# A change to a kernel

A Trainium2 kernel in raw Bass. Each change is traced through the code before it is run; then its result is given, and at the end why.

## The inputs

From the reference program:

~~~python
kernel_name = 'mk_xattn_seq_d1_seqx_r2_9019f8'
~~~

The reference program's inputs, by name, type and shape:

~~~text
x: float32 [8, 1024, 1024]
ctx_2048: float32 [8, 64, 1024]
mask_BxS2_bf1: bool [8, 64]
L0_xattn_Wq: float32 [1024, 1024]
L0_xattn_Wk: float32 [1024, 1024]
L0_xattn_Wv: float32 [1024, 1024]
L0_xattn_Wo: float32 [1024, 1024]
L0_xattn_ln_gamma: float32 [1024]
L0_xattn_ln_beta: float32 [1024]
L0_xattn_gate: float32 [1]
~~~

## The kernel

This version passes the check below. Parts that the changes do not touch are left out, as marked.

~~~python
from contextlib import ExitStack
import concourse.bass as bass
from concourse import mybir
ALU = mybir.AluOpType
ACT = mybir.ActivationFunctionType
AX = mybir.AxisListType
F32 = mybir.dt.float32
F32R = mybir.dt.float32r
U8 = mybir.dt.uint8
P = 128
EPS = 1e-5
HEAD = 64
def xattn_kernel(nc, x, x_t, ctx_x, mask, wq_t, wk_t, wv_t, wo_t, gamma, beta, gate, out):
    rows, D = x.shape
    B, S = mask.shape
    T = rows // B
    TB = 512
    NBLK = T // TB
    NC = D // P
    UNITS = NBLK * NC
    TILES = T // P
    TPB = TB // P
    CT = B * S // P
    G = NC // 2
    GROUPS = TPB * 2
    WSLOTS = 4
    SCORES_LAG, TRANSPOSE_LAG, VALUES_LAG, STORE_LAG = 1, 2, 3, 4
    assert NBLK == 2 and NC == 8 and CT == 4 and B * S == TB
    k_scr = nc.dram_tensor("k_scratch", [P, NC, B * S], F32, kind="Internal").ap()
    vhi_scr = nc.dram_tensor("v_hi_scratch", [B * S, D], F32, kind="Internal").ap()
    vlo_scr = nc.dram_tensor("v_lo_scratch", [B * S, D], F32, kind="Internal").ap()
    ot_scr = nc.dram_tensor("o_t_scratch", [B * D, T], F32, kind="Internal").ap()
    with ExitStack() as ctx:
        def sb(name, shape, dt=F32):
            return ctx.enter_context(nc.sbuf_tensor(name, shape, dt))
        def sem(name):
            return ctx.enter_context(nc.semaphore(name))
        def sems(name, n):
            return [sem(f"{name}{i}") for i in range(n)]
        banks = ctx.enter_context(nc.psum_tensor("banks", [P, 8, 512], F32))
        w_hi = sb("w_hi", [P, NC, D], F32R)
        w_lo = sb("w_lo", [P, NC, D], F32R)
        act_in = sb("act_in", [P, NC, TB])
        act_hi = sb("act_hi", [P, 2, NC, TB], F32R)
        act_lo = sb("act_lo", [P, 2, NC, TB], F32R)
        w_stage = sb("w_stage", [P, WSLOTS, D])
        k_diag = sb("k_diag", [P, NC, P])
# ... lines 48 to 60 left out
        tanh_gate = sb("tanh_gate", [P, 1])
# ... lines 62 to 77 left out
        res = [probs[:, 0:2, :], probs[:, 2:4, :], q_t[:, :, :], o_t[:, :, :]]
        consts_in = sem("consts_in")
# ... lines 80 to 83 left out
        gate_ready = sem("gate_ready")
        ctx_in = sems("ctx_in", CT)
# ... lines 86 to 97 left out
        qo_lo_made = sem("qo_lo_made")
# ... lines 99 to 107 left out
        act_loaded = sems("act_loaded", NC)
        act_hi_made = sem("act_hi_made")
        act_lo_made = sem("act_lo_made")
        q_done = sem("q_done")
        q_copied = sem("q_copied")
        scores_done = sem("scores_done")
        masked = sem("masked")
# ... lines 115 to 120 left out
        p_transposed = sem("p_transposed")
        p_hi_made = sem("p_hi_made")
        p_lo_made = sem("p_lo_made")
        o_done = sem("o_done")
        o_copied = sem("o_copied")
        o_stored = sems("o_stored", 2)
        res_in = sems("res_in", 4)
        out_done = sem("out_done")
        out_added = sem("out_added")
        out_stored = sems("out_stored", 4)
        def wait(eng, s, value):
            if not isinstance(value, int) or value > 0:
                eng.wait_ge(s, value)
        def steps(b, lags):
            for j in range(UNITS):
                for stage, lag in lags:
                    ju = j - lag
                    if ju >= 0:
                        stage(b, ju)
                    elif not isinstance(b, int) or b > 0:
                        stage(b - 1, ju + UNITS)
        def all_batches(eng, lags, between=lambda j: None):
            steps(0, lags)
            with eng.Fori(1, B - 1) as b:
                steps(b, lags)
            steps(B - 1, lags)
            for j in range(max(lag for _, lag in lags)):
                for stage, lag in lags:
                    if j < lag:
                        stage(B - 1, j - lag + UNITS)
                between(j)
        WO_CHUNKS = {0: range(0, 3), 1: range(3, 6), 2: range(6, NC)}
        def weight_chunk(w):
            c = w % NC
            return (wk_t, wv_t, wq_t, wo_t)[w // NC][c * P:(c + 1) * P, :]
        def split_target(w):
            if NC <= w < 2 * NC:
                return ring_hi[:, w % WSLOTS, :], ring_lo[:, w % WSLOTS, :]
            return w_hi[:, w % NC, :], w_lo[:, w % NC, :]
        block = ctx.enter_context(nc.Block())
        @block.sync
        def _(sp):
            def load_weight(w):
                if w - WSLOTS >= 2 * NC:
                    sp.wait_ge(qo_lo_made, w - WSLOTS - 2 * NC + 1)
                else:
                    wait(sp, kv_lo_made, w - WSLOTS + 1)
                sp.dma_start(w_stage[:, w % WSLOTS, :], weight_chunk(w)).then_inc(w_in[w % WSLOTS], 16)
            def load_act(b, blk, c, src):
                sp.dma_start(act_in[:, c, :], src[bass.ds(b * D + c * P, P), blk * TB:(blk + 1) * TB]
                             ).then_inc(act_loaded[c], 16)
            def load_k(b, q):
                for h in range(2):
# ... lines 174 to 176 left out
            def load_v(b, q):
                for h in range(2):
                    r = slice(h * HEAD, (h + 1) * HEAD)
                    for diag, scr in ((v_diag_hi, vhi_scr), (v_diag_lo, vlo_scr)):
                        src = scr[bass.ds(b * S, S), 2 * q * P:(2 * q + 2) * P].rearrange(
                            "s (g e) -> s g e", g=2)[:, :, r]
                        sp.dma_start(diag[r, 2 * q:2 * q + 2, r].bitcast(F32), src).then_inc(v_in[q], 16)
# ... lines 184 to 204 left out
            def load_second_block(chunks):
                for c in chunks:
                    sp.wait_ge(act_lo_made, c + 1)
                    load_act(0, 1, c, x_t)
            load_second_block(range(0, NC // 2))
            for i in range(2 * CT):
                sp.wait_ge(v_lo_copied, i + 1)
                r, cols = slice(i // 2 * P, (i // 2 + 1) * P), slice(i % 2 * 512, (i % 2 + 1) * 512)
                sp.dma_start(vhi_scr[r, cols], v_out_hi[i]).then_inc(v_stored[i], 16)
                sp.dma_start(vlo_scr[r, cols], v_out_lo[i]).then_inc(v_stored[i], 16)
            load_second_block(range(NC // 2, NC))
            for s in v_stored:
# ... lines 217 to 219 left out
            for w in range(24, 24 + WSLOTS):
                load_weight(w)
            def store_o(b, j):
                u = b * UNITS + j
                sp.wait_ge(o_copied, u + 1)
                sp.dma_start(ot_scr[bass.ds(b * D + j % NC * P, P), j // NC * TB:(j // NC + 1) * TB],
                             o_t[:, j % 2, :]).then_inc(o_stored[j % 2], 16)
            def load_next_kv(b, j):
                if j < NC or j % 2 == 0 or (isinstance(b, int) and b == B - 1):
                    return
                sp.wait_ge(o_done, b * UNITS + j + 1)
                load_k(b + 1, (j - NC) // 2)
                load_v(b + 1, (j - NC) // 2)
            def load_block_after_next(b, j):
                blk, c = j // NC, j % NC
                sp.wait_ge(act_lo_made, (b * NBLK + blk + 1) * NC + c + 1)
                if isinstance(b, int) and b == B - 1:
                    sp.wait_ge(o_stored[c % 2], 16 * ((blk * NC + c) // 2 + 1))
                    load_act(0, blk, c, ot_scr)
                else:
                    load_act(b + 1, blk, c, x_t)
            all_batches(sp, [(load_block_after_next, 0), (store_o, STORE_LAG), (load_next_kv, STORE_LAG)],
                        lambda j: [load_weight(w) for w in {0: (28, 29, 30), 1: (31,)}.get(j, ())])
            for s in o_stored:
                sp.wait_ge(s, 16 * B * UNITS // 2)
            def load_res(b, j):
                v = b * TILES + j
                if isinstance(b, int) and b == 0 and j < 4:
                    sp.wait_ge(p_transposed, B * UNITS)
                else:
                    sp.wait_ge(out_stored[j % 4], 16 * (b * (TILES // 4) + j // 4))
                sp.dma_start(res[j % 4], x[bass.ds(v * P, P), :].rearrange("p (a n) -> p a n", a=2)
                             ).then_inc(res_in[j % 4], 16)
            def load_out_block(b, j):
                blk = j // TPB
                if isinstance(b, int) and b == B - 1:
                    return
                for c in (2 * (j % TPB), 2 * (j % TPB) + 1):
                    sp.wait_ge(act_lo_made, ((B + b) * NBLK + blk + 1) * NC + c + 1)
                    load_act(b + 1, blk, c, ot_scr)
            def store_out(b, j):
                v = b * TILES + j
                sp.wait_ge(out_added, v + 1)
                sp.dma_start(out[bass.ds(v * P, P), :].rearrange("p (a n) -> p a n", a=2), res[j % 4]
                             ).then_inc(out_stored[j % 4], 16)
            def out_batch(b):
                last = isinstance(b, int) and b == B - 1
                for j in range(TILES):
                    if j + 2 < TILES:
                        load_res(b, j + 2)
                    elif not last:
                        load_res(b + 1, j + 2 - TILES)
                    load_out_block(b, j)
                    store_out(b, j)
            load_res(0, 0)
            load_res(0, 1)
            out_batch(0)
# ... lines 277 to 279 left out
            for s in out_stored:
                sp.wait_ge(s, 16 * B * TILES // 4)
        @block.gpsimd
        def _(pool):
            nc.gpsimd.memset(ident[:], 0.0).then_inc(ident_zero, 1)
            pool.wait_ge(ident_zero, 1)
            nc.gpsimd.affine_select(out=ident[:], in_=ident[:], compare_op=ALU.not_equal, fill=1.0, base=0,
                                    pattern=[[-1, P]], channel_multiplier=1).then_inc(ident_made, 1)
            nc.gpsimd.memset(neg_half[:], -0.5).then_inc(ident_zero, 1)
            pool.wait_ge(ident_zero, 2)
            for i in range(CT):
                pool.wait_ge(var_added, i + 1)
                nc.gpsimd.tensor_tensor(rstd[:, i:i + 1], var_eps[:, i:i + 1], neg_half[:], ALU.pow
                                        ).then_inc(rstd_made, 1)
            for w in range(2 * NC):
                if w == NC:
                    nc.gpsimd.memset(k_diag[:], 0.0).then_inc(diag_zeroed, 1)
                    nc.gpsimd.memset(v_diag_hi[:].bitcast(F32), 0.0).then_inc(diag_zeroed, 1)
                    nc.gpsimd.memset(v_diag_lo[:].bitcast(F32), 0.0).then_inc(diag_zeroed, 1)
                hi, lo = split_target(w)
                pool.wait_ge(w_hi_made, w + 1)
                nc.gpsimd.tensor_tensor(lo, w_stage[:, w % WSLOTS, :], hi.bitcast(F32), ALU.subtract
                                        ).then_inc(kv_lo_made, 1)
            def split_lo(n, par, c):
                pool.wait_ge(act_hi_made, n * NC + c + 1)
                nc.gpsimd.tensor_tensor(act_lo[:, par, c, :], act_in[:, c, :], act_hi[:, par, c, :].bitcast(F32),
                                        ALU.subtract).then_inc(act_lo_made, 1)
            for c in range(NC):
                split_lo(0, 0, c)
            def normalise(b, j):
                u = b * UNITS + j
                pr = probs[:, j % 4, :].rearrange("p (g s) -> p g s", s=S)
                rec = row_rec[:, j % 2, :].unsqueeze(2).to_broadcast([P, GROUPS, S])
                pool.wait_ge(rec_done, u + 1)
                nc.gpsimd.tensor_tensor(pr, pr, rec, ALU.mult).then_inc(probs_done, 1)
            def split_next(b, j):
                split_lo(b * NBLK + j // NC + 1, (j // NC + 1) % 2, j % NC)
            all_batches(pool, [(split_next, 0), (normalise, TRANSPOSE_LAG)])
            def out_batch(b):
                for j in range(TILES):
                    blk = j // TPB
                    if isinstance(b, int) and b == B - 1 and blk == 1:
                        continue
                    for c in (2 * (j % TPB), 2 * (j % TPB) + 1):
                        split_lo((B + b) * NBLK + blk + 1, (blk + 1) % 2, c)
            with pool.Fori(0, B - 1) as b:
                out_batch(b)
            out_batch(B - 1)
        @block.scalar
        def _(act):
            def split_weight_hi(w):
                act.wait_ge(w_in[w % WSLOTS], 16 * (w // WSLOTS + 1))
                if NC + WSLOTS <= w < 2 * NC:
                    act.wait_ge(wv_used, w - NC - WSLOTS + 1)
                elif w == 2 * NC:
                    act.wait_ge(k_done, 2)
                nc.scalar.copy(split_target(w)[0], w_stage[:, w % WSLOTS, :]).then_inc(w_hi_made, 1)
            def split_hi(n, par, c):
                nc.scalar.copy(act_hi[:, par, c, :], act_in[:, c, :]).then_inc(act_hi_made, 1)
# ... lines 339 to 359 left out
            def split_first_block(chunks):
                for c in chunks:
                    act.wait_ge(act_loaded[c], 16)
                    act.wait_ge(wv_used, 5 + c // 2)
                    split_hi(0, 0, c)
            def copy_v_hi(banks_):
                for i in banks_:
                    nc.scalar.copy(v_out_hi[i].bitcast(F32R), banks[:, i, :]).then_inc(v_hi_copied, 1)
            split_first_block(range(0, NC - 2))
            act.wait_ge(wv_used, NC)
            act.wait_ge(qo_lo_made, NC)
            copy_v_hi(range(0, 1))
            split_first_block(range(NC - 2, NC))
            copy_v_hi(range(1, 2 * CT))
            def copy_q(b, j):
                u = b * UNITS + j
                act.wait_ge(q_done, u + 1)
                wait(act, scores_done, u - 1)
                nc.scalar.copy(q_t[:, j % 2, :], banks[:, j % 2, :]).then_inc(q_copied, 1)
            def split_next(b, j):
                n = b * NBLK + j // NC
                act.wait_ge(act_loaded[j % NC], 16 * (n + 2))
                if j % NC == 0:
                    if isinstance(b, int) and b == 0 and j == 0:
                        act.wait_ge(wv_used, NC)
                    else:
                        act.wait_ge(q_done, n * NC)
                split_hi(n + 1, (j // NC + 1) % 2, j % NC)
            def exponential(b, j):
                u = b * UNITS + j
                act.wait_ge(shifted, u + 1)
                nc.scalar.activation(probs[:, j % 4, :], probs[:, j % 4, :], ACT.Exp).then_inc(exp_done, 1)
            def split_p_hi(b, j):
# ... lines 393 to 397 left out
                nc.scalar.copy(p_hi[:, j % 2, :], banks[:, 4 + j % 2, :]).then_inc(p_hi_made, 1)
            def copy_o(b, j):
                u = b * UNITS + j
                act.wait_ge(o_done, u + 1)
                wait(act, o_stored[j % 2], b * (16 * UNITS // 2) + 16 * (j // 2))
                if isinstance(b, int) and b == 0 and j < 2:
                    act.wait_ge(v_stored[4 + j], 32)
                nc.scalar.copy(o_t[:, j % 2, :], banks[:, 6 + j % 2, :]).then_inc(o_copied, 1)
            def split_wo_hi(j):
                act.wait_ge(q_done, B * UNITS)
                for c in WO_CHUNKS.get(j, ()):
                    split_weight_hi(3 * NC + c)
            all_batches(act, [(copy_q, 1), (split_p_hi, VALUES_LAG), (split_next, 0),
                              (copy_o, STORE_LAG), (exponential, SCORES_LAG)], split_wo_hi)
            def out_batch(b):
                for j in range(TILES):
                    blk = j // TPB
                    if isinstance(b, int) and b == B - 1 and blk == 1:
                        continue
                    n = (B + b) * NBLK + blk
                    for c in (2 * (j % TPB), 2 * (j % TPB) + 1):
                        act.wait_ge(act_loaded[c], 16 * (n + 2))
                        if c == 0:
                            if isinstance(b, int) and b == 0 and j == 0:
                                act.wait_ge(q_done, B * UNITS)
                            else:
                                act.wait_ge(out_done, (b * NBLK + blk) * TPB)
                        split_hi(n + 1, (blk + 1) % 2, c)
            out_batch(0)
            with act.Fori(1, B - 1) as b:
                out_batch(b)
            out_batch(B - 1)
        @block.vector
        def _(dve):
            def normalise_context(i):
                dve.wait_ge(rstd_made, i + 1)
                nc.vector.tensor_scalar(ctx_n[:, i, :], ctx_n[:, i, :], mean_var[:, i, 0:1], rstd[:, i:i + 1],
                                        ALU.subtract, ALU.mult).then_inc(normed, 1)
            for i in range(CT):
                dve.wait_ge(ctx_in[i], 16)
# ... lines 438 to 447 left out
            def split_weight_lo(w):
                hi, lo = split_target(w)
                dve.wait_ge(w_hi_made, w + 1)
                nc.vector.tensor_tensor(lo, w_stage[:, w % WSLOTS, :], hi.bitcast(F32), ALU.subtract
                                        ).then_inc(qo_lo_made, 1)
            dve.wait_ge(consts_in, 64)
            for c in range(NC):
                dve.wait_ge(a_transposed, c + 1)
                if c >= 2:
                    dve.wait_ge(a_lo_made, c - 1)
                nc.vector.tensor_scalar(q_t[:, c % 2, :], banks[:, 4 + c % 4, :], gamma_s[:, c:c + 1], beta_s[:, c:c + 1],
                                        ALU.mult, ALU.add).then_inc(a_scaled, 1)
                dve.wait_ge(a_hi_made, c + 1)
                nc.vector.tensor_tensor(a_lo[:, c, :], q_t[:, c % 2, :], a_hi[:, c, :].bitcast(F32), ALU.subtract
# ... lines 462 to 479 left out
            def grouped(j):
                return probs[:, j % 4, :].rearrange("p (g s) -> p g s", s=S)
# ... lines 482 to 504 left out
            def shift(b, j):
                u = b * UNITS + j
                dve.wait_ge(max_done, u + 1)
                top = neg_max[:, j % 2, :].unsqueeze(2).to_broadcast([P, GROUPS, S])
                nc.vector.tensor_tensor(grouped(j), grouped(j), top, ALU.add).then_inc(shifted, 1)
            all_batches(dve, [(sum_rows, TRANSPOSE_LAG), (split_p_lo, VALUES_LAG), (invert_sums, TRANSPOSE_LAG),
                              (mask_scores, SCORES_LAG), (row_max, SCORES_LAG), (shift, SCORES_LAG)],
                        lambda j: [split_weight_lo(3 * NC + c) for c in WO_CHUNKS[j]])
            def out_batch(b):
                for j in range(TILES):
                    v = b * TILES + j
                    if isinstance(b, int) and b == 0 and j == 0:
                        dve.wait_ge(gate_ready, 1)
                    dve.wait_ge(out_done, v + 1)
                    dve.wait_ge(res_in[j % 4], 16 * (b * (TILES // 4) + j // 4 + 1))
                    k = 2 * (j % 4)
                    nc.vector.scalar_tensor_tensor(out=res[j % 4], in0=banks[:, k:k + 2, :], scalar=tanh_gate[:, 0:1],
                                                   in1=res[j % 4], op0=ALU.mult, op1=ALU.add).then_inc(out_added, 1)
            out_batch(0)
            with dve.Fori(1, B - 1) as b:
                out_batch(b)
            out_batch(B - 1)
        @block.tensor
        def _(pe):
            def product(to, w_parts, m_parts, first, last):
                (wh, wl), (mh, ml) = w_parts, m_parts
                pe.matmul(to, wl, mh, start=first, stop=False)
                pe.matmul(to, wh, ml, start=False, stop=False)
                return pe.matmul(to, wh, mh, start=False, stop=last)
# ... lines 534 to 570 left out
            def q_part(b, j, chunks):
                u, blk, p = b * UNITS + j, j // NC, j % NC
                n = b * NBLK + blk
                if 0 in chunks:
                    wait(pe, q_copied, u - 1)
                    if isinstance(b, int) and b == 0 and j < 2:
                        pe.wait_ge(v_lo_copied, j + 1)
                    if isinstance(b, int) and b == 0 and j == 0:
                        pe.wait_ge(qo_lo_made, NC)
                for c in chunks:
                    if p == 0:
                        pe.wait_ge(act_lo_made, n * NC + c + 1)
                    cols = slice(p * P, (p + 1) * P)
                    m = product(banks[:, j % 2, :], (w_hi[:, c, cols], w_lo[:, c, cols]),
# ... lines 585 to 587 left out
            def q_first(b, j):
                q_part(b, j, range(0, NC // 2))
            def q_second(b, j):
                q_part(b, j, range(NC // 2, NC))
# ... lines 592 to 614 left out
            def values(b, j):
                u, p = b * UNITS + j, j % NC
                pe.wait_ge(p_lo_made, u + 1)
                wait(pe, o_copied, u - 1)
                if isinstance(b, int) and b == 0 and j < 2:
                    pe.wait_ge(v_lo_copied, 7 + j)
# ... lines 621 to 624 left out
            def out_tile(b, j, chunks):
                v, blk, t = b * TILES + j, j // TPB, j % TPB
                n = (B + b) * NBLK + blk
                if 0 in chunks:
                    if isinstance(b, int) and b == 0 and j < 4:
                        pe.wait_ge((q_copied, masked, p_lo_made, o_copied)[j], B * UNITS)
                    else:
                        pe.wait_ge(out_added, v - 3)
                for c in chunks:
                    if t == 0:
                        pe.wait_ge(act_lo_made, n * NC + c + 1)
                    if isinstance(b, int) and b == 0 and j == 0:
                        pe.wait_ge(qo_lo_made, NC + c + 1)
                    rows_ = slice(t * P, (t + 1) * P)
                    for h in range(2):
                        cols = slice(h * 512, (h + 1) * 512)
                        m = product(banks[:, 2 * (j % 4) + h, :],
                                    (act_hi[:, blk, c, rows_], act_lo[:, blk, c, rows_]),
                                    (w_hi[:, c, cols], w_lo[:, c, cols]), c == 0, c == NC - 1)
                if NC - 1 in chunks:
                    m.then_inc(out_done, 1)
            all_batches(pe, [(q_first, 0), (scores, SCORES_LAG), (q_second, 0), (values, VALUES_LAG),
                             (transpose_p, TRANSPOSE_LAG)], lambda j: out_tile(0, 0, WO_CHUNKS[j]))
            def out_batch(b):
                for j in range(TILES):
                    if not (isinstance(b, int) and b == 0 and j == 0):
                        out_tile(b, j, range(NC))
            out_batch(0)
            with pe.Fori(1, B - 1) as b:
                out_batch(b)
            out_batch(B - 1)
def kernel(x, ctx_2048, mask_BxS2_bf1, L0_xattn_Wq, L0_xattn_Wk, L0_xattn_Wv, L0_xattn_Wo,
           L0_xattn_ln_gamma, L0_xattn_ln_beta, L0_xattn_gate):
    import numpy as np
    import concourse.bacc as bacc
    from concourse.bass_utils import run_bass_kernel_spmd
    x = np.asarray(x)
    b, t, d = x.shape
    def laid(a):
        return np.ascontiguousarray(a)
    arrays = {
        "x": laid(x.reshape(b * t, d)),
        "x_t": laid(x.transpose(0, 2, 1).reshape(b * d, t)),
        "ctx_x": laid(np.asarray(ctx_2048).reshape(-1, d)),
        "mask": laid(np.asarray(mask_BxS2_bf1)),
        "wq_t": laid(np.asarray(L0_xattn_Wq).T),
        "wk_t": laid(np.asarray(L0_xattn_Wk).T),
        "wv_t": laid(np.asarray(L0_xattn_Wv).T),
        "wo_t": laid(np.asarray(L0_xattn_Wo).T),
        "gamma": laid(np.asarray(L0_xattn_ln_gamma).reshape(-1, P).T),
        "beta": laid(np.asarray(L0_xattn_ln_beta).reshape(-1, P).T),
        "gate": laid(np.asarray(L0_xattn_gate)),
    }
    nc = bacc.Bacc("TRN2", target_bir_lowering=False, num_devices=1)
    args = [nc.dram_tensor(name, a.shape, mybir.dt.from_np(a.dtype), kind="ExternalInput").ap()
            for name, a in arrays.items()]
    out = nc.dram_tensor("out", (b * t, d), F32, kind="ExternalOutput").ap()
    xattn_kernel(nc, *args, out)
    r = run_bass_kernel_spmd(nc, [arrays], core_ids=[0])
    return r.results[0]["out"].reshape(b, t, d)
~~~

## The check

Each version is built for the chip and then run in the instruction-level simulator with its race detector on. The run must end, and the outputs must be finite and agree with the reference within bounds. A version can fail by a data race, a semaphore race, a deadlock, NaN or inf, wrong values, a read of memory that it has not written, or a refusal by the build. The simulator fills memory that was never written with NaN and refuses most reads of bytes that still belong to an earlier tile.

## Change 1, to the kernel above

~~~diff
--- before.py
+++ after.py
@@ -76,12 +76,15 @@
         v_out_lo = [probs[:, i, :] for i in range(4)] + [o_t[:, i, :] for i in range(2)] + \
                    [p_hi[:, i, :].bitcast(F32) for i in range(2)]
         res = [probs[:, 0:2, :], probs[:, 2:4, :], q_t[:, :, :], o_t[:, :, :]]
+        wo_sum = sb("wo_sum", [P, 2, TB])
+        neg_tanh_gate = sb("neg_tanh_gate", [P, 1])
         consts_in = sem("consts_in")
         ident_zero = sem("ident_zero")
         ident_made = sem("ident_made")
         diag_zeroed = sem("diag_zeroed")
         mask_step = sem("mask_step")
         gate_ready = sem("gate_ready")
+        gate_negated = sem("gate_negated")
         ctx_in = sems("ctx_in", CT)
         stats_made = sem("stats_made")
         mean_made = sem("mean_made")
@@ -95,7 +98,7 @@
         w_in = sems("w_in", WSLOTS)
         w_hi_made = sem("w_hi_made")
         kv_lo_made = sem("kv_lo_made")
-        qo_lo_made = sem("qo_lo_made")
+        wq_lo_made = sem("wq_lo_made")
         k_done = sem("k_done")
         wv_used = sem("wv_used")
         k_copied = sem("k_copied")
@@ -124,45 +127,100 @@
         o_done = sem("o_done")
         o_copied = sem("o_copied")
         o_stored = sems("o_stored", 2)
+        wo_in = sems("wo_in", NC)
+        wo_hi_made = sem("wo_hi_made")
+        wo_early_lo = sem("wo_early_lo")
+        wo_summed = sem("wo_summed")
+        wo_lo_made = sem("wo_lo_made")
+        o_block_in = sems("o_block_in", 2)
+        part_summed = sem("part_summed")
+        part_hi_made = sem("part_hi_made")
+        part_lo_made = sem("part_lo_made")
+        product_done = sem("product_done")
+        consumed = sem("consumed")
         res_in = sems("res_in", 4)
-        out_done = sem("out_done")
-        out_added = sem("out_added")
         out_stored = sems("out_stored", 4)
         def wait(eng, s, value):
             if not isinstance(value, int) or value > 0:
                 eng.wait_ge(s, value)
-        def steps(b, lags):
-            for j in range(UNITS):
+        def steps(b, lags, count):
+            for j in range(count):
                 for stage, lag in lags:
                     ju = j - lag
                     if ju >= 0:
                         stage(b, ju)
                     elif not isinstance(b, int) or b > 0:
-                        stage(b - 1, ju + UNITS)
-        def all_batches(eng, lags, between=lambda j: None):
-            steps(0, lags)
+                        stage(b - 1, ju + count)
+        def all_batches(eng, lags, between=lambda j: None, count=UNITS):
+            steps(0, lags, count)
             with eng.Fori(1, B - 1) as b:
-                steps(b, lags)
-            steps(B - 1, lags)
+                steps(b, lags, count)
+            steps(B - 1, lags, count)
             for j in range(max(lag for _, lag in lags)):
                 for stage, lag in lags:
                     if j < lag:
-                        stage(B - 1, j - lag + UNITS)
+                        stage(B - 1, j - lag + count)
                 between(j)
-        WO_CHUNKS = {0: range(0, 3), 1: range(3, 6), 2: range(6, NC)}
         def weight_chunk(w):
             c = w % NC
-            return (wk_t, wv_t, wq_t, wo_t)[w // NC][c * P:(c + 1) * P, :]
+            return (wk_t, wv_t, wq_t)[w // NC][c * P:(c + 1) * P, :]
         def split_target(w):
             if NC <= w < 2 * NC:
                 return ring_hi[:, w % WSLOTS, :], ring_lo[:, w % WSLOTS, :]
             return w_hi[:, w % NC, :], w_lo[:, w % NC, :]
+        PRODUCTS = {
+            1: (((0, 0), +1, (1, 1)), ((0, 0), +1, (1, 1)), (((0, 0), +1), ((1, 1), +1))),
+            2: (((1, 0), +1, (1, 1)), ((0, 0), 0, None), (((1, 0), +1), ((1, 1), -1))),
+            3: (((0, 0), 0, None), ((0, 1), -1, (1, 1)), (((0, 1), +1), ((1, 1), +1))),
+            4: (((1, 1), 0, None), ((1, 0), -1, (0, 0)), (((0, 0), +1), ((1, 0), +1))),
+            5: (((0, 0), +1, (0, 1)), ((1, 1), 0, None), (((0, 0), -1), ((0, 1), +1))),
+            6: (((1, 0), -1, (0, 0)), ((0, 0), +1, (0, 1)), (((1, 1), +1),)),
+            7: (((0, 1), -1, (1, 1)), ((1, 0), +1, (1, 1)), (((0, 0), +1),)),
+        }
+        ORDER = (2, 5, 3, 7, 4, 6, 1)
+        HC = NC // 2
+        PAIRS = T // (2 * P)
+        ITEMS = len(ORDER) * PAIRS
+        RING, PBANKS = 4, 7
+        CONSUME_LAG = 4
+        EARLY = 2 * HC
+        def items(b):
+            first = isinstance(b, int) and b == 0
+            tiles = [[0, 1], [2], [3]] if first else [[0], [1], [2], [3]]
+            return [(m, g) for group in tiles for m in ORDER for g in group]
+        def sums_before(b, k):
+            return sum(PRODUCTS[m][0][1] != 0 for m, _ in items(b)[:k])
+        SUMS = sums_before(0, ITEMS)
+        stage_pieces = w_stage[:].rearrange("p s (h t) -> p (s h) t", h=2)
+        o_block = [act_in[:], stage_pieces]
+        o_sum = k_diag[:].rearrange("p (s c) t -> p s c t", s=2)
+        def o_part(g, rc):
+            (r, c), tok = rc, (g % 2) * 2 * P
+            return o_block[g // 2][:, c * HC:(c + 1) * HC, tok + r * P:tok + (r + 1) * P]
+        def ring(k):
+            s = HC + k % RING
+            return (act_hi[:, 1, s, :].rearrange("p (c t) -> p c t", c=HC),
+                    act_lo[:, 1, s, :].rearrange("p (c t) -> p c t", c=HC))
+        def wo_parts(m):
+            if m in (2, 5):
+                r = slice(0, HC) if m == 2 else slice(HC, NC)
+                return act_hi[:, 0, r, :], act_lo[:, 0, r, :]
+            if m == 1:
+                return act_hi[:, 1, 0:HC, :], act_lo[:, 1, 0:HC, :]
+            q = 2 * (3, 7, 4, 6).index(m)
+            return (w_hi[:, q:q + 2, :].rearrange("p a (b n) -> p (a b) n", b=2),
+                    w_lo[:, q:q + 2, :].rearrange("p a (b n) -> p (a b) n", b=2))
+        WO_SUMS = {3: ((0, 2), (1, 1)), 7: ((0, 3), (1, 1)), 4: ((0, 3), (1, 2)), 6: ((1, 2), (0, 4)),
+                   1: ((0, 5), (1, 3))}
+        WO_LOADS = [(0, 1, (0, 0), None), (1, 1, (1, 1), None), (0, 2, (0, 1), None), (0, 3, (1, 0), 3),
+                    (1, 2, (0, 0), 7), (0, 4, (0, 1), 4), (1, 3, (1, 1), 6), (0, 5, (0, 0), 6)]
+        SUMMED = ORDER[2:]
         block = ctx.enter_context(nc.Block())
         @block.sync
         def _(sp):
             def load_weight(w):
                 if w - WSLOTS >= 2 * NC:
-                    sp.wait_ge(qo_lo_made, w - WSLOTS - 2 * NC + 1)
+                    sp.wait_ge(wq_lo_made, w - WSLOTS - 2 * NC + 1)
                 else:
                     wait(sp, kv_lo_made, w - WSLOTS + 1)
                 sp.dma_start(w_stage[:, w % WSLOTS, :], weight_chunk(w)).then_inc(w_in[w % WSLOTS], 16)
@@ -217,8 +275,18 @@
                 sp.wait_ge(s, 32)
             for q in range(G):
                 load_v(0, q)
-            for w in range(24, 24 + WSLOTS):
-                load_weight(w)
+            def load_wo(half, gen, rc, after):
+                r, c = rc
+                for i in range(HC):
+                    if after:
+                        sp.wait_ge(wo_summed, SUMMED.index(after) * HC + i + 1)
+                    elif gen == 2:
+                        sp.wait_ge(wo_early_lo, i + 1)
+                    sp.dma_start(stage_pieces[:, half * HC + i, :],
+                                 wo_t[(r * HC + i) * P:(r * HC + i + 1) * P, c * 512:(c + 1) * 512]
+                                 ).then_inc(wo_in[half * HC + i], 16)
+            load_wo(*WO_LOADS[0])
+            load_wo(*WO_LOADS[1])
             def store_o(b, j):
                 u = b * UNITS + j
                 sp.wait_ge(o_copied, u + 1)
@@ -232,6 +300,8 @@
                 load_v(b + 1, (j - NC) // 2)
             def load_block_after_next(b, j):
                 blk, c = j // NC, j % NC
+                if isinstance(b, int) and b == B - 1 and blk == 1:
+                    return
                 sp.wait_ge(act_lo_made, (b * NBLK + blk + 1) * NC + c + 1)
                 if isinstance(b, int) and b == B - 1:
                     sp.wait_ge(o_stored[c % 2], 16 * ((blk * NC + c) // 2 + 1))
@@ -239,46 +309,52 @@
                 else:
                     load_act(b + 1, blk, c, x_t)
             all_batches(sp, [(load_block_after_next, 0), (store_o, STORE_LAG), (load_next_kv, STORE_LAG)],
-                        lambda j: [load_weight(w) for w in {0: (28, 29, 30), 1: (31,)}.get(j, ())])
+                        lambda j: load_wo(*WO_LOADS[2]) if j == 0 else None)
             for s in o_stored:
                 sp.wait_ge(s, 16 * B * UNITS // 2)
-            def load_res(b, j):
-                v = b * TILES + j
-                if isinstance(b, int) and b == 0 and j < 4:
-                    sp.wait_ge(p_transposed, B * UNITS)
+            sp.wait_ge(p_transposed, B * UNITS)
+            def tile_rows(ap, b, g, r):
+                return ap[bass.ds(b * T + (2 * g + r) * P, P), :].rearrange("p (a n) -> p a n", a=2)
+            def load_res(b, g):
+                for r in range(2):
+                    t = 2 * (g % 2) + r
+                    wait(sp, out_stored[t], 16 * (2 * b + g // 2))
+                    sp.dma_start(res[t], tile_rows(x, b, g, r)).then_inc(res_in[t], 16)
+            def store_out(b, g):
+                first = isinstance(b, int) and b == 0 and g < 2
+                sp.wait_ge(consumed, 2 * len(ORDER) if first else b * ITEMS + (g + 1) * len(ORDER))
+                for r in range(2):
+                    t = 2 * (g % 2) + r
+                    sp.dma_start(tile_rows(out, b, g, r), res[t]).then_inc(out_stored[t], 16)
+            def load_o_block(b, blk):
+                src = ot_scr[bass.ds(b * D, D), blk * TB:(blk + 1) * TB].rearrange("(c p) t -> p c t", p=P)
+                sp.dma_start(o_block[blk], src).then_inc(o_block_in[blk], 16)
+            def out_batch(b):
+                if isinstance(b, int) and b == 0:
+                    sp.wait_ge(wo_summed, len(SUMMED) * HC)
                 else:
-                    sp.wait_ge(out_stored[j % 4], 16 * (b * (TILES // 4) + j // 4))
-                sp.dma_start(res[j % 4], x[bass.ds(v * P, P), :].rearrange("p (a n) -> p a n", a=2)
-                             ).then_inc(res_in[j % 4], 16)
-            def load_out_block(b, j):
-                blk = j // TPB
-                if isinstance(b, int) and b == B - 1:
-                    return
-                for c in (2 * (j % TPB), 2 * (j % TPB) + 1):
-                    sp.wait_ge(act_lo_made, ((B + b) * NBLK + blk + 1) * NC + c + 1)
-                    load_act(b + 1, blk, c, ot_scr)
-            def store_out(b, j):
-                v = b * TILES + j
-                sp.wait_ge(out_added, v + 1)
-                sp.dma_start(out[bass.ds(v * P, P), :].rearrange("p (a n) -> p a n", a=2), res[j % 4]
-                             ).then_inc(out_stored[j % 4], 16)
-            def out_batch(b):
-                last = isinstance(b, int) and b == B - 1
-                for j in range(TILES):
-                    if j + 2 < TILES:
-                        load_res(b, j + 2)
-                    elif not last:
-                        load_res(b + 1, j + 2 - TILES)
-                    load_out_block(b, j)
-                    store_out(b, j)
+                    sp.wait_ge(part_lo_made, b * ITEMS)
+                load_o_block(b, 1)
+                for g in range(2):
+                    store_out(b, g)
+                    load_res(b, g + 2)
+                if not (isinstance(b, int) and b == B - 1):
+                    sp.wait_ge(part_lo_made, b * ITEMS + ITEMS // 2)
+                    load_o_block(b + 1, 0)
+                for g in range(2, PAIRS):
+                    store_out(b, g)
+                    if not (isinstance(b, int) and b == B - 1):
+                        load_res(b + 1, g - 2)
             load_res(0, 0)
             load_res(0, 1)
+            for load in WO_LOADS[3:]:
+                load_wo(*load)
             out_batch(0)
             with sp.Fori(1, B - 1) as b:
                 out_batch(b)
             out_batch(B - 1)
             for s in out_stored:
-                sp.wait_ge(s, 16 * B * TILES // 4)
+                sp.wait_ge(s, 16 * B * PAIRS // 2)
         @block.gpsimd
         def _(pool):
             nc.gpsimd.memset(ident[:], 0.0).then_inc(ident_zero, 1)
@@ -313,18 +389,51 @@
                 pool.wait_ge(rec_done, u + 1)
                 nc.gpsimd.tensor_tensor(pr, pr, rec, ALU.mult).then_inc(probs_done, 1)
             def split_next(b, j):
+                if isinstance(b, int) and b == B - 1 and j >= NC:
+                    k = j - NC
+                    hi, lo = wo_parts(ORDER[k // HC])
+                    pool.wait_ge(wo_hi_made, k + 1)
+                    nc.gpsimd.tensor_tensor(lo[:, k % HC, :], stage_pieces[:, k, :], hi[:, k % HC, :].bitcast(F32),
+                                            ALU.subtract).then_inc(wo_early_lo, 1)
+                    return
                 split_lo(b * NBLK + j // NC + 1, (j // NC + 1) % 2, j % NC)
-            all_batches(pool, [(split_next, 0), (normalise, TRANSPOSE_LAG)])
-            def out_batch(b):
-                for j in range(TILES):
-                    blk = j // TPB
-                    if isinstance(b, int) and b == B - 1 and blk == 1:
-                        continue
-                    for c in (2 * (j % TPB), 2 * (j % TPB) + 1):
-                        split_lo((B + b) * NBLK + blk + 1, (blk + 1) % 2, c)
-            with pool.Fori(0, B - 1) as b:
-                out_batch(b)
-            out_batch(B - 1)
+            def sum_o(b, k):
+                m, g = items(b)[k]
+                (one, sign, other), _, _ = PRODUCTS[m]
+                if sign == 0:
+                    return
+                n = sums_before(b, k)
+                if n >= 2 or not isinstance(b, int) or b > 0:
+                    bb, nn = (b, n - 2) if n >= 2 else (b - 1, n - 2 + SUMS)
+                    kk = max(i for i in range(ITEMS) if sums_before(bb, i) == nn
+                             and PRODUCTS[items(bb)[i][0]][0][1] != 0)
+                    pool.wait_ge(part_lo_made, bb * ITEMS + kk + 1)
+                if isinstance(b, int) and b == 0 and g < 2:
+                    if k == 0:
+                        for c in range(NC):
+                            pool.wait_ge(act_loaded[c], 16 * (B * NBLK + 1))
+                        pool.wait_ge(scores_done, B * UNITS)
+                elif k % len(ORDER) == 0:
+                    pool.wait_ge(o_block_in[g // 2], 16 * (b + (1 if g // 2 else 0)))
+                nc.gpsimd.tensor_tensor(o_sum[:, n % 2], o_part(g, one), o_part(g, other),
+                                        ALU.add if sign > 0 else ALU.subtract).then_inc(part_summed, 1)
+            def sum_wo(b, k):
+                if not (isinstance(b, int) and b == 0 and k % 2 == 0 and k // 2 < len(SUMMED)):
+                    return
+                m = SUMMED[k // 2]
+                (h1, gen1), (h2, gen2) = WO_SUMS[m]
+                for c in range(HC):
+                    n = k // 2 * HC + c
+                    pool.wait_ge(wo_in[h1 * HC + c], 16 * gen1)
+                    pool.wait_ge(wo_in[h2 * HC + c], 16 * gen2)
+                    wait(pool, wo_lo_made, n - 1)
+                    nc.gpsimd.tensor_tensor(wo_sum[:, n % 2, :], stage_pieces[:, h1 * HC + c, :],
+                                            stage_pieces[:, h2 * HC + c, :],
+                                            ALU.add if PRODUCTS[m][1][1] > 0 else ALU.subtract
+                                            ).then_inc(wo_summed, 1)
+            all_batches(pool, [(split_next, 0), (normalise, TRANSPOSE_LAG)], lambda j: sum_o(0, j))
+            all_batches(pool, [(lambda b, k: None if isinstance(b, int) and b == 0 and k < 2 else sum_o(b, k), 0),
+                               (sum_wo, 0)], count=ITEMS)
         @block.scalar
         def _(act):
             def split_weight_hi(w):
@@ -367,7 +476,7 @@
                     nc.scalar.copy(v_out_hi[i].bitcast(F32R), banks[:, i, :]).then_inc(v_hi_copied, 1)
             split_first_block(range(0, NC - 2))
             act.wait_ge(wv_used, NC)
-            act.wait_ge(qo_lo_made, NC)
+            act.wait_ge(wq_lo_made, NC)
             copy_v_hi(range(0, 1))
             split_first_block(range(NC - 2, NC))
             copy_v_hi(range(1, 2 * CT))
@@ -378,6 +487,14 @@
                 nc.scalar.copy(q_t[:, j % 2, :], banks[:, j % 2, :]).then_inc(q_copied, 1)
             def split_next(b, j):
                 n = b * NBLK + j // NC
+                if isinstance(b, int) and b == B - 1 and j >= NC:
+                    k = j - NC
+                    act.wait_ge(wo_in[k], 16)
+                    if k == 0:
+                        act.wait_ge(q_done, n * NC)
+                    nc.scalar.copy(wo_parts(ORDER[k // HC])[0][:, k % HC, :], stage_pieces[:, k, :]
+                                   ).then_inc(wo_hi_made, 1)
+                    return
                 act.wait_ge(act_loaded[j % NC], 16 * (n + 2))
                 if j % NC == 0:
                     if isinstance(b, int) and b == 0 and j == 0:
@@ -403,30 +520,33 @@
                 if isinstance(b, int) and b == 0 and j < 2:
                     act.wait_ge(v_stored[4 + j], 32)
                 nc.scalar.copy(o_t[:, j % 2, :], banks[:, 6 + j % 2, :]).then_inc(o_copied, 1)
-            def split_wo_hi(j):
-                act.wait_ge(q_done, B * UNITS)
-                for c in WO_CHUNKS.get(j, ()):
-                    split_weight_hi(3 * NC + c)
+            def split_o_hi(b, k):
+                m, g = items(b)[k]
+                (one, sign, _), _, _ = PRODUCTS[m]
+                if isinstance(b, int) and b == 0 and k < RING:
+                    act.wait_ge(q_done, B * UNITS)
+                else:
+                    act.wait_ge(product_done, b * ITEMS + k - RING + 1)
+                n = sums_before(b, k)
+                if sign:
+                    act.wait_ge(part_summed, b * SUMS + n + 1)
+                    src = o_sum[:, n % 2]
+                else:
+                    act.wait_ge(part_summed, b * SUMS + n)
+                    src = o_part(g, one)
+                nc.scalar.copy(ring(k)[0], src).then_inc(part_hi_made, 1)
+            def split_wo_hi(b, k):
+                if not (isinstance(b, int) and b == 0 and k % 2 == 0 and k // 2 < len(SUMMED)):
+                    return
+                for c in range(HC):
+                    n = k // 2 * HC + c
+                    act.wait_ge(wo_summed, n + 1)
+                    nc.scalar.copy(wo_parts(SUMMED[k // 2])[0][:, c, :], wo_sum[:, n % 2, :]).then_inc(wo_hi_made, 1)
             all_batches(act, [(copy_q, 1), (split_p_hi, VALUES_LAG), (split_next, 0),
-                              (copy_o, STORE_LAG), (exponential, SCORES_LAG)], split_wo_hi)
-            def out_batch(b):
-                for j in range(TILES):
-                    blk = j // TPB
-                    if isinstance(b, int) and b == B - 1 and blk == 1:
-                        continue
-                    n = (B + b) * NBLK + blk
-                    for c in (2 * (j % TPB), 2 * (j % TPB) + 1):
-                        act.wait_ge(act_loaded[c], 16 * (n + 2))
-                        if c == 0:
-                            if isinstance(b, int) and b == 0 and j == 0:
-                                act.wait_ge(q_done, B * UNITS)
-                            else:
-                                act.wait_ge(out_done, (b * NBLK + blk) * TPB)
-                        split_hi(n + 1, (blk + 1) % 2, c)
-            out_batch(0)
-            with act.Fori(1, B - 1) as b:
-                out_batch(b)
-            out_batch(B - 1)
+                              (copy_o, STORE_LAG), (exponential, SCORES_LAG)],
+                        lambda j: split_o_hi(0, j) if j < 3 else None)
+            all_batches(act, [(lambda b, k: None if isinstance(b, int) and b == 0 and k < 3 else split_o_hi(b, k), 0),
+                              (split_wo_hi, 0)], count=ITEMS)
         @block.vector
         def _(dve):
             def normalise_context(i):
@@ -449,7 +569,7 @@
                 hi, lo = split_target(w)
                 dve.wait_ge(w_hi_made, w + 1)
                 nc.vector.tensor_tensor(lo, w_stage[:, w % WSLOTS, :], hi.bitcast(F32), ALU.subtract
-                                        ).then_inc(qo_lo_made, 1)
+                                        ).then_inc(wq_lo_made, 1)
             dve.wait_ge(consts_in, 64)
             for c in range(NC):
                 dve.wait_ge(a_transposed, c + 1)
@@ -507,23 +627,44 @@
                 dve.wait_ge(max_done, u + 1)
                 top = neg_max[:, j % 2, :].unsqueeze(2).to_broadcast([P, GROUPS, S])
                 nc.vector.tensor_tensor(grouped(j), grouped(j), top, ALU.add).then_inc(shifted, 1)
+            def split_o_lo(b, k):
+                m, g = items(b)[k]
+                (one, sign, _), _, _ = PRODUCTS[m]
+                hi, lo = ring(k)
+                dve.wait_ge(part_hi_made, b * ITEMS + k + 1)
+                src = o_sum[:, sums_before(b, k) % 2] if sign else o_part(g, one)
+                nc.vector.tensor_tensor(lo, src, hi.bitcast(F32), ALU.subtract).then_inc(part_lo_made, 1)
             all_batches(dve, [(sum_rows, TRANSPOSE_LAG), (split_p_lo, VALUES_LAG), (invert_sums, TRANSPOSE_LAG),
                               (mask_scores, SCORES_LAG), (row_max, SCORES_LAG), (shift, SCORES_LAG)],
-                        lambda j: [split_weight_lo(3 * NC + c) for c in WO_CHUNKS[j]])
-            def out_batch(b):
-                for j in range(TILES):
-                    v = b * TILES + j
-                    if isinstance(b, int) and b == 0 and j == 0:
-                        dve.wait_ge(gate_ready, 1)
-                    dve.wait_ge(out_done, v + 1)
-                    dve.wait_ge(res_in[j % 4], 16 * (b * (TILES // 4) + j // 4 + 1))
-                    k = 2 * (j % 4)
-                    nc.vector.scalar_tensor_tensor(out=res[j % 4], in0=banks[:, k:k + 2, :], scalar=tanh_gate[:, 0:1],
-                                                   in1=res[j % 4], op0=ALU.mult, op1=ALU.add).then_inc(out_added, 1)
-            out_batch(0)
-            with dve.Fori(1, B - 1) as b:
-                out_batch(b)
-            out_batch(B - 1)
+                        lambda j: split_o_lo(0, j))
+            dve.wait_ge(gate_ready, 1)
+            nc.vector.tensor_scalar(neg_tanh_gate[:], tanh_gate[:], -1.0, None, ALU.mult).then_inc(gate_negated, 1)
+            dve.wait_ge(gate_negated, 1)
+            def split_wo_lo(b, k):
+                if not (isinstance(b, int) and b == 0 and k % 2 == 0 and k // 2 < len(SUMMED)):
+                    return
+                hi, lo = wo_parts(SUMMED[k // 2])
+                for c in range(HC):
+                    n = k // 2 * HC + c
+                    dve.wait_ge(wo_hi_made, EARLY + n + 1)
+                    nc.vector.tensor_tensor(lo[:, c, :], wo_sum[:, n % 2, :], hi[:, c, :].bitcast(F32), ALU.subtract
+                                            ).then_inc(wo_lo_made, 1)
+            def consume(b, k):
+                m, g = items(b)[k]
+                dve.wait_ge(product_done, b * ITEMS + k + 1)
+                wait(dve, consumed, b * ITEMS + k)
+                if m == ORDER[0]:
+                    for r in range(2):
+                        dve.wait_ge(res_in[2 * (g % 2) + r], 16 * (2 * b + g // 2 + 1))
+                uses = PRODUCTS[m][2]
+                for (r, c), sign in uses:
+                    to = res[2 * (g % 2) + r][:, c, :]
+                    by = tanh_gate if sign > 0 else neg_tanh_gate
+                    last = nc.vector.scalar_tensor_tensor(out=to, in0=banks[:, k % PBANKS, :], scalar=by[:, 0:1],
+                                                          in1=to, op0=ALU.mult, op1=ALU.add)
+                last.then_inc(consumed, 1)
+            all_batches(dve, [(lambda b, k: None if isinstance(b, int) and b == 0 and k < 3 else split_o_lo(b, k), 0),
+                              (split_wo_lo, 0), (consume, CONSUME_LAG)], count=ITEMS)
         @block.tensor
         def _(pe):
             def product(to, w_parts, m_parts, first, last):
@@ -576,7 +717,7 @@
                     if isinstance(b, int) and b == 0 and j < 2:
                         pe.wait_ge(v_lo_copied, j + 1)
                     if isinstance(b, int) and b == 0 and j == 0:
-                        pe.wait_ge(qo_lo_made, NC)
+                        pe.wait_ge(wq_lo_made, NC)
                 for c in chunks:
                     if p == 0:
                         pe.wait_ge(act_lo_made, n * NC + c + 1)
@@ -622,37 +763,29 @@
                     pe.wait_ge(v_in[p // 2], 64 * b + 64)
                 product(banks[:, 6 + j % 2, :], (v_diag_hi[:, p, :], v_diag_lo[:, p, :]),
                         (p_hi[:, j % 2, :], p_lo[:, j % 2, :]), True, True).then_inc(o_done, 1)
-            def out_tile(b, j, chunks):
-                v, blk, t = b * TILES + j, j // TPB, j % TPB
-                n = (B + b) * NBLK + blk
-                if 0 in chunks:
-                    if isinstance(b, int) and b == 0 and j < 4:
-                        pe.wait_ge((q_copied, masked, p_lo_made, o_copied)[j], B * UNITS)
-                    else:
-                        pe.wait_ge(out_added, v - 3)
-                for c in chunks:
-                    if t == 0:
-                        pe.wait_ge(act_lo_made, n * NC + c + 1)
-                    if isinstance(b, int) and b == 0 and j == 0:
-                        pe.wait_ge(qo_lo_made, NC + c + 1)
-                    rows_ = slice(t * P, (t + 1) * P)
-                    for h in range(2):
-                        cols = slice(h * 512, (h + 1) * 512)
-                        m = product(banks[:, 2 * (j % 4) + h, :],
-                                    (act_hi[:, blk, c, rows_], act_lo[:, blk, c, rows_]),
-                                    (w_hi[:, c, cols], w_lo[:, c, cols]), c == 0, c == NC - 1)
-                if NC - 1 in chunks:
-                    m.then_inc(out_done, 1)
+            def out_product(b, k):
+                m, g = items(b)[k]
+                first = isinstance(b, int) and b == 0
+                if first and k < PBANKS:
+                    pe.wait_ge((q_copied, q_copied, masked, masked, p_lo_made, p_lo_made, o_copied)[k], B * UNITS)
+                else:
+                    pe.wait_ge(consumed, b * ITEMS + k - PBANKS + 1)
+                pe.wait_ge(part_lo_made, b * ITEMS + k + 1)
+                o_hi, o_lo = ring(k)
+                w_hi_, w_lo_ = wo_parts(m)
+                for c in range(HC):
+                    if first and g == 0:
+                        if m in SUMMED:
+                            pe.wait_ge(wo_lo_made, SUMMED.index(m) * HC + c + 1)
+                        else:
+                            pe.wait_ge(wo_early_lo, ORDER.index(m) * HC + c + 1)
+                    last = product(banks[:, k % PBANKS, :], (o_hi[:, c, :], o_lo[:, c, :]),
+                                   (w_hi_[:, c, :], w_lo_[:, c, :]), c == 0, c == HC - 1)
+                last.then_inc(product_done, 1)
             all_batches(pe, [(q_first, 0), (scores, SCORES_LAG), (q_second, 0), (values, VALUES_LAG),
-                             (transpose_p, TRANSPOSE_LAG)], lambda j: out_tile(0, 0, WO_CHUNKS[j]))
-            def out_batch(b):
-                for j in range(TILES):
-                    if not (isinstance(b, int) and b == 0 and j == 0):
-                        out_tile(b, j, range(NC))
-            out_batch(0)
-            with pe.Fori(1, B - 1) as b:
-                out_batch(b)
-            out_batch(B - 1)
+                             (transpose_p, TRANSPOSE_LAG)], lambda j: out_product(0, j))
+            all_batches(pe, [(lambda b, k: None if isinstance(b, int) and b == 0 and k < 3 else out_product(b, k), 0)],
+                        count=ITEMS)
 def kernel(x, ctx_2048, mask_BxS2_bf1, L0_xattn_Wq, L0_xattn_Wk, L0_xattn_Wv, L0_xattn_Wo,
            L0_xattn_ln_gamma, L0_xattn_ln_beta, L0_xattn_gate):
     import numpy as np
~~~

### Trace

1. The hunks, in order.
- New SBUF `wo_sum` [P,2,512], `neg_tanh_gate` [P,1], semaphore `gate_negated`; `qo_lo_made` becomes `wq_lo_made`.
- New semaphores: `wo_in[8]`, `wo_hi_made`, `wo_early_lo`, `wo_summed`, `wo_lo_made`, `o_block_in[2]`, `part_*`, `product_done`, `consumed`. `out_done` and `out_added` go.
- `steps`/`all_batches` gain `count`.
- Tables: `PRODUCTS`, `ORDER`, `items`, `WO_SUMS`, `WO_LOADS`. Views over `act_in`, `w_stage`, `k_diag`, `act_hi/lo`, `w_hi/lo`.
- sp: `load_wo`, new residual/output/O block loads.
- pool: early Wo lo, `sum_o`, `sum_wo`.
- scalar: early Wo hi, `split_o_hi`, `split_wo_hi`.
- vector: `split_o_lo`, `split_wo_lo`, `consume`.
- tensor: `out_product` on banks 0 to 6.

2. Is the algebra right? Items 1 to 7 are the seven Strassen products: for example 2 is (A10+A11)W00 into C10 and minus C11, and 6 is (A10-A00)(W00+W01) into C11. C00 = M1+M4-M5+M7 and C11 = M1-M2+M3+M6 match the third entries. `WO_LOADS` gives half 0 W00, W01, W10, W01, W00 (generations 1 to 5) and half 1 W11, W00, W11. `WO_SUMS` for 3 reads W01-W11, for 7 W10+W11, for 4 W10-W00, for 6 W00+W01, for 1 W00+W11. All agree.

3. Shapes: `stage_pieces` is [P,8,512]; `o_sum` is [P,2,4,128]; a ring slot is 512 columns seen as [P,4,128], and `o_part` is [P,4,128]. A product is a 128-column stationary operand against a 512-column moving operand, one bank. GpSimd operands are all in SBUF. The legal forms hold.

4. The first two `load_wo` calls have no wait of their own, where `load_weight(24..27)` waited for the Wq lo splits. Can they overwrite `w_stage` early? sp has already waited for `v_lo_copied`; the scalar engine runs `act.wait_ge(wq_lo_made, NC)` before `copy_v_hi(range(0, 1))`. The vector line linking `v_hi_copied` to `v_lo_copied` is left out, so the printed part of the chain shows no fault but is not complete.

5. Early Wo targets are `act_hi[:,0]`, written at last batch j=8..15. `act.wait_ge(q_done, n * NC)` with n=2(B-1)+1 covers every query unit of block 0 of that batch. Pool writes `act_lo[:,0]` after `wo_hi_made`, so it inherits that wait. The second load of half 0 waits for `wo_early_lo` i+1, after both readers of piece i. Closed.

6. First banks: k=0,1 wait for `q_copied`, 2,3 for `masked`, 4,5 for `p_lo_made`, 6 for `o_copied`, all at B*UNITS. Later trips wait for `consumed` k-6, the previous user of bank k%7. Since 28 divides by 7 and by 4, and SUMS=20 is even, bank, ring and sum slots continue across batches.

7. Now the handover between the two `all_batches` on each engine. The number of `between` calls is the largest lag of the engine: pool 2, vector 3, tensor 3, scalar 4 (with `if j < 3`).
- Pool: `sum_o(0,0)`, `sum_o(0,1)`; then in the second sequence k=0: the lambda skips `k < 2`, and `sum_wo(0,0)` runs.
- Scalar: `split_o_hi(0,0)`, `(0,1)`, `(0,2)`; only then k=0 with `split_wo_hi(0,0)`.
- Vector: `split_o_lo(0,0)`, `(0,1)`, `(0,2)`; only then `split_wo_lo(0,0)`.
Pool therefore begins the Wo sums one item earlier than the other two. Does that matter?

8. Run `sum_wo(0,0)`, m=3. `wo_in[0..3]` reach 32 and `wo_in[4..7]` 16 from loads already issued, the gen 2 one in the sp drain at j=0. c=0: n=0, `wait(pool, wo_lo_made, n - 1)` is skipped for -1. c=1: value 0, skipped. `wo_summed` is 2. c=2: n=2, a real wait for `wo_lo_made >= 1`.

9. Who raises `wo_lo_made` to 1? Only `split_wo_lo`, n=0, on the vector engine, after `dve.wait_ge(wo_hi_made, EARLY + n + 1)`, that is 9. The early splits give 8; the ninth is `split_wo_hi` c=0 on the scalar engine, which stands behind `split_o_hi(0,2)` there.

10. What does `split_o_hi(0,2)` need? `items(0)` starts (2,0),(2,1),(5,0). Item 2 is product 5 with sign +1, `sums_before(0,2)` = 2, so `act.wait_ge(part_summed, b * SUMS + n + 1)` asks for 3. Since k=2 < RING, its other wait is `q_done`, which is met. `part_summed` is raised only by `sum_o`; pool has issued two, giving 2. The third is `sum_o(0,2)` at k=2 of pool's second sequence, behind `sum_wo(0,0)`.

11. The cycle: pool holds at `wo_lo_made >= 1`; scalar holds at `part_summed >= 3`; vector holds at `split_o_lo(0,2)` for `part_hi_made >= 3`. Could a queue overtake? The Trainium skill's PSUM page states that the ScalarE, VectorE and GpSimdE queues are strict FIFO, and only TensorE pulls weight loads ahead. Nothing else increments these semaphores. No timing avoids it.

12. Is an earlier stall or race visible? `sum_o(0,0)` waits for `act_loaded` 16*(2B+1), exactly 2B x blocks plus one O block, and for `scores_done` B*UNITS, which the tensor engine reaches in its drain at j=0 ahead of `out_product(0,0)`. `split_o_hi(0,0)` and `(0,1)` follow with `part_summed` 1 and 2. sp loads the residuals once `o_stored` and `p_transposed` cover `o_t`, `q_t` and `probs`. It then stops in `load_wo(0,3,...)` at i=2, wanting `wo_summed` 3.

13. Remaining places: `consume` touches disjoint residual pieces within an item and waits for the previous `consumed`; `neg_tanh_gate` is fenced by `gate_negated`. These are never reached. The SBUF total cannot be formed from the printed lines; growth is about 4 KiB.

14. Forecast: the pool, scalar and vector queues wait on each other at the third chunk of the first Wo sum, on every schedule. No fault visible before that point outranks it, so the run should hang.

Verdict before the run: it deadlocks (chance of passing: 3 in 100).

### Result

The version deadlocked.

~~~text
DeadlockException: Deadlock detected!
simulate(): machine quiescent with 9 timeline(s) still parked — deadlock:
  Core 0: DVE waits for ACT, ACT waits for PL, PL waits for DVE.
  The program has branches, so an instruction said to be still to come may never run.
  Core 0: DVE is stuck at I-3757 (TensorTensor, kernel.py:636): part_hi_made (Sem194) is 2 and must be >= 3. ACT I-2503 (TensorCopy, kernel.py:537) would add 1, but ACT is stuck at it; 81 more instructions would add to it.
  Core 0: ACT is stuck at I-2503 (TensorCopy, kernel.py:537): part_summed (Sem193) is 2 and must be >= 3. PL I-1412 (TensorTensor, kernel.py:418) would add 1, but comes 3 instructions after I-1406, where PL is stuck; 57 more instructions would add to it.
  Core 0: PL is stuck at I-1406 (TensorTensor, kernel.py:430): wo_lo_made (Sem190) is 0 and must be >= 1. DVE I-3762 (TensorTensor, kernel.py:650) would add 1, but comes 3 instructions after I-3757, where DVE is stuck; 19 more instructions would add to it.
  Core 0: PE is stuck at I-7072 (EventSemaphore, just before kernel.py:672): part_lo_made (Sem195) is 2 and must be >= 3. DVE I-3757 (TensorTensor, kernel.py:636) would add 1, but DVE is stuck at it; 81 more instructions would add to it.
  Core 0: SP is stuck at I-796 (DMACopy, kernel.py:293): o_copied (Sem176) is 127 and must be >= 128. ACT I-2506
~~~

## Trying a fix

Steps 7 to 11 found it: `wo_lo_made` (PL, I-1406), `part_summed` (ACT, I-2503) and `part_hi_made` (DVE, I-3757) close the ring. Pool must issue `sum_o(0, 2)` before `sum_wo(0, 0)`, as scalar and vector order their work. The message's SP line is cut.

~~~diff
--- before.py
+++ after.py
@@ -432,6 +432,7 @@
                                             ALU.add if PRODUCTS[m][1][1] > 0 else ALU.subtract
                                             ).then_inc(wo_summed, 1)
-            all_batches(pool, [(split_next, 0), (normalise, TRANSPOSE_LAG)], lambda j: sum_o(0, j))
-            all_batches(pool, [(lambda b, k: None if isinstance(b, int) and b == 0 and k < 2 else sum_o(b, k), 0),
+            all_batches(pool, [(split_next, 0), (normalise, TRANSPOSE_LAG)],
+                        lambda j: [sum_o(0, k) for k in ((0,), (1, 2))[j]])
+            all_batches(pool, [(lambda b, k: None if isinstance(b, int) and b == 0 and k < 3 else sum_o(b, k), 0),
                                (sum_wo, 0)], count=ITEMS)
         @block.scalar
~~~

`sum_o(0, 2)` now follows the last `normalise` and waits only for `part_lo_made` 1, which `split_o_lo(0, 0)` supplies without any Wo sum. The third `part_summed` frees scalar, then vector, before the first Wo sum needs `wo_lo_made`. No count or slot changes. The output phase's batch loops, the residual handling in `consume` and the numerics have not yet run, so a hidden fault there is the remaining risk; the printed waits and generation counts agree. Chance of passing: 88 in 100.

The patched version passed the check.

The run confirms that issuing `sum_o(0, 2)` first cures the deadlock, and that the batch loops, `consume` and the values hold in the simulator; the patched version was not run on a chip. Nothing of the change is undone. It gives up one possible overlap: the first Wo sum now stands behind the wait for `part_lo_made` 1. Scalar, vector and tensor already drain three items, so no other printed place needs the same mend.

## Why change 1 failed

The rule that decides the case comes from the code and from the Trainium skill's PSUM page, already used in step 11: the waits between in-order queues, taken together with the order inside each queue, must form no cycle. Before the change, pool issued nothing between its drain trips, and its later `split_lo` waited only for `act_hi_made`. The Wo splits ran from scalar to vector, so no pool instruction waited for a Wo count from vector.

A chip would hang too, since these three engines' queues are FIFO and no timing alters the counts (not run).

The trace in hindsight. The forecast before the first run was right, and steps 7 to 11 decided it. Step 12 is false in "It then stops in `load_wo(0,3,...)` at i=2". The message has SP at a DMACopy with `o_copied` 127 of 128, which is the last `store_o`, before `load_res(0, 0)`, so the residual loads were not reached either. The missing count is the last `copy_o`, which scalar issues at drain j=3, after the stuck `split_o_hi(0,2)`. The first run gets past the early Wo loads that step 4 could not close, and no race is reported there. What comes after the stall was left unsettled by that run; the patched version runs it clean in the simulator.

To carry over. When work is issued early in a drain and engines drain a different number of trips, list each engine's order across the handover and check that no engine puts a wait ahead of an item when the count it waits for cannot come until that item is issued. Starting a new chain early closes no such cycle where its waits do not depend on that item.
